# Overlap and reordering in the node-projection pass (split layer-norm scales, stores on the SP queue), routing constants hoisted, router bias added on VectorE

A Trainium2 kernel in raw Bass, reviewed for correctness before it was run.

## The reference

~~~python
import numpy as np
import jax
import jax.numpy as jnp
def _softmax(x, axis=-1):
    return jax.nn.softmax(x, axis=axis)
def _gelu(x):
    return jax.nn.gelu(x, approximate=True)
def _silu(x):
    return jax.nn.silu(x)
def _sigmoid(x):
    return jax.nn.sigmoid(x)
def _layernorm(x, axis=-1, eps=1e-05):
    m = jnp.mean(x, axis=axis, keepdims=True)
    v = jnp.var(x, axis=axis, keepdims=True)
    return (x - m) / jnp.sqrt(v + eps)
def _scatter_add(tgt, idx, src, axis=0):
    return tgt.at[idx].add(src)
def _segment_sum(src, seg, n):
    return jax.ops.segment_sum(src, seg, n)
kernel_name = 'mk_gnn_ffn_d1_gnn_r8_42f988'
def setup_inputs(seed: int=0):
    np.random.seed(seed)
    _w = jnp.asarray
    def _rec_inputs():
        import jax
        import jax.numpy as jnp
        _gk = jax.random.key(seed)
        x = -0.0006008 + 1.001 * jax.random.normal(jax.random.fold_in(_gk, 1), (6250, 256), jnp.float32)
        src = jax.random.randint(jax.random.fold_in(_gk, 2), (100000,), 0, 6250, jnp.int32)
        dst = jax.random.randint(jax.random.fold_in(_gk, 3), (100000,), 0, 6250, jnp.int32)
        _o = jnp.argsort(dst, stable=True)
        src = src[_o]
        dst = dst[_o]
        return (x, src, dst)
    x, src, dst = _rec_inputs()
    def _L0_gnn_setup():
        import jax, jax.numpy as jnp
        import numpy as np
        N_NODES = 1250
        key = jax.random.key(seed)
        k1, k2, k3, k4 = jax.random.split(key, 4)
        h = jax.random.normal(k1, (N_NODES, 256), dtype=jnp.float32)
        edge_index = jax.random.randint(k2, (2, 40000), 0, N_NODES, dtype=jnp.int64)
        W = jax.random.normal(k3, (256, 512), dtype=jnp.float32) * (1.0 / np.sqrt(512.0))
        b = jax.random.normal(k4, (256,), dtype=jnp.float32) * 0.01
        return {'h': h, 'edge_index': edge_index, 'W': W, 'b': b}
    _L0_gnn_all = _L0_gnn_setup()
    _L0_gnn_in = {k: v for k, v in _L0_gnn_all.items() if k in ('W', 'b')}
    del _L0_gnn_all
    def _L0_ffn_setup():
        import jax, jax.numpy as jnp
        import numpy as np
        E = 8
        K = 2
        D = 256
        H = 512
        DOUT = 256
        EPS = 1e-05
        key = jax.random.key(seed)
        ks = jax.random.split(key, 9)
        s = 0.02
        return {'x': jax.random.normal(ks[0], (4, 1024, D), jnp.float32), 'gamma': 1.0 + 0.05 * jax.random.normal(ks[1], (D,), jnp.float32), 'beta': 0.05 * jax.random.normal(ks[2], (D,), jnp.float32), 'Wr': 0.01 * jax.random.normal(ks[3], (D, E), jnp.float32), 'br': jnp.zeros((E,), jnp.float32), 'W1': s * jax.random.normal(ks[4], (E, D, H), jnp.float32), 'b1': s * jax.random.normal(ks[5], (E, H), jnp.float32), 'W2': s * jax.random.normal(ks[6], (E, H, DOUT), jnp.float32), 'b2': s * jax.random.normal(ks[7], (E, DOUT), jnp.float32)}
    _L0_ffn_all = _L0_ffn_setup()
    _L0_ffn_in = {k: v for k, v in _L0_ffn_all.items() if k in ('gamma', 'beta', 'Wr', 'br', 'W1', 'b1', 'W2', 'b2')}
    del _L0_ffn_all
    return {'x': x, 'src': src, 'dst': dst, 'L0_gnn_W': _L0_gnn_in['W'], 'L0_gnn_b': _L0_gnn_in['b'], 'L0_ffn_gamma': _L0_ffn_in['gamma'], 'L0_ffn_beta': _L0_ffn_in['beta'], 'L0_ffn_Wr': _L0_ffn_in['Wr'], 'L0_ffn_br': _L0_ffn_in['br'], 'L0_ffn_W1': _L0_ffn_in['W1'], 'L0_ffn_b1': _L0_ffn_in['b1'], 'L0_ffn_W2': _L0_ffn_in['W2'], 'L0_ffn_b2': _L0_ffn_in['b2']}
def reference(x, src, dst, L0_gnn_W, L0_gnn_b, L0_ffn_gamma, L0_ffn_beta, L0_ffn_Wr, L0_ffn_br, L0_ffn_W1, L0_ffn_b1, L0_ffn_W2, L0_ffn_b2):
    import jax
    import jax.numpy as jnp
    def _L0_gnn_ref(h, edge_index, W, b):
        import jax, jax.numpy as jnp
        import numpy as np
        N_NODES = 1250
        src, dst = (edge_index[0], edge_index[1])
        n = h.shape[0]
        msg_sum = jax.ops.segment_sum(h[src], dst, num_segments=n)
        deg = jax.ops.segment_sum(jnp.ones_like(src, dtype=h.dtype), dst, num_segments=n)
        agg = msg_sum / jnp.maximum(deg, 1.0)[:, None]
        h_total = jnp.concatenate([h, agg], axis=1)
        return h_total @ W.T + b
    def _L0_ffn_ref(x, gamma, beta, Wr, br, W1, b1, W2, b2):
        import jax, jax.numpy as jnp
        import numpy as np
        E = 8
        K = 2
        D = 256
        H = 512
        DOUT = 256
        EPS = 1e-05
        mu = jnp.mean(x, axis=-1, keepdims=True)
        var = jnp.mean(jnp.square(x - mu), axis=-1, keepdims=True)
        xn = (x - mu) * jax.lax.rsqrt(var + EPS) * gamma + beta
        logits = jnp.einsum('bsd,de->bse', xn, Wr) + br
        top_vals, top_idx = jax.lax.top_k(logits, K)
        w = jax.nn.softmax(top_vals, axis=-1)
        w_full = jnp.einsum('bsk,bske->bse', w, jax.nn.one_hot(top_idx, E, dtype=w.dtype))
        y = jnp.zeros(x.shape[:-1] + (DOUT,), x.dtype)
        for e in range(E):
            h = jax.nn.gelu(jnp.einsum('bsd,dh->bsh', xn, W1[e]) + b1[e], approximate=False)
            y_e = jnp.einsum('bsh,hd->bsd', h, W2[e]) + b2[e]
            y = y + y_e * w_full[..., e, None]
        return y
    edge_index = jnp.stack([src, dst])
    x = x + _L0_gnn_ref(_layernorm(x, axis=-1), edge_index, L0_gnn_W, L0_gnn_b)
    x = x + _L0_ffn_ref(_layernorm(x, axis=-1)[None], L0_ffn_gamma, L0_ffn_beta, L0_ffn_Wr, L0_ffn_br, L0_ffn_W1, L0_ffn_b1, L0_ffn_W2, L0_ffn_b2)[0]
    return x
_drawn_inputs = setup_inputs
def setup_inputs(seed=0):
    import zlib
    import numpy as np
    out = dict(_drawn_inputs(seed))
    spreads = {'L0_ffn_br': (0.0, 0.1)}
    factors = {'L0_gnn_b': 7.441,
     'L0_ffn_gamma': 7.443,
     'L0_ffn_beta': 6.444,
     'L0_ffn_b1': 8.0,
     'L0_ffn_b2': 5.237}
    for name, (base, spread) in spreads.items():
        noise = np.random.default_rng([zlib.crc32(name.encode()), seed]).standard_normal(out[name].shape)
        drawn = base * np.exp(spread * noise) if base else spread * noise
        out[name] = jnp.asarray(drawn.astype(out[name].dtype))
    for name, factor in factors.items():
        out[name] = (out[name] * factor).astype(out[name].dtype)
    return out
~~~

## The kernel before

This version passed the check below.

Parts that the change does not touch are left out, as marked.

~~~python
from contextlib import ExitStack
import concourse.bass as bass
from concourse import mybir
F32 = mybir.dt.float32
BF16 = mybir.dt.bfloat16
I32 = mybir.dt.int32
U32 = mybir.dt.uint32
ALU = mybir.AluOpType
ACT = mybir.ActivationFunctionType
AX_X = mybir.AxisListType.X
ds = bass.ds
P = 128
CREDIT = 16
EPS = 1e-5
class Event:
    def __init__(self, nc, name, per=1, credit_by=None):
        self.sem = nc.alloc_semaphore(name)
        self.per, self.done, self.credit = per, 0, 0
        if credit_by is not None:
            self.credit = per
            credit_by.sem_inc(self.sem, per)
    def inc(self, instruction):
        instruction.then_inc(self.sem, 1)
        self.done += 1
        return self.done
    def wait(self, engine, n=None, round=0, back=0, apart=False):
        n = self.per if n is None else n
        value = round * self.per + (n + self.credit - back * self.per)
        if apart and not isinstance(round, int):
            value = engine.to_reg(value)
            engine.wait_ge(self.sem, 1)
        engine.wait_ge(self.sem, value)
class Chain(Event):
    def begin(self, round=0):
        self.done, self.round = 0, round
    def then(self, engine, instruction, apart=False):
        n = self.inc(instruction)
        self.wait(engine, n, self.round, apart=apart)
        return n
    def end(self):
        assert self.done == self.per, (self.done, self.per)
def build(nc, x, src, dst, gnn_w, gnn_b, gamma, beta, wr, br, w1, b1, w2, b2, out):
    pe, dve, act, pool, sp = nc.tensor, nc.vector, nc.scalar, nc.gpsimd, nc.sync
    N, D = x.shape
    (E,) = src.shape
    X, _, H = w1.shape
    DO = w2.shape[2]
    DC = D // P
    HC = H // P
    NT = -(-N // P)
    ET = -(-E // P)
    TAIL = N - (NT - 1) * P
    B = 7
    NB = NT // B
    assert NT == B * NB and NB % 2 == 1 and D == 256 and DO == D and H == 512 and X == 8
    SPR = 17
    STEPS = SPR * NT
    assert STEPS >= ET + NT - 1
    HALF = 9
    SB = STEPS // B
    assert SB * B == STEPS and SB <= P
    TABLE = STEPS - NT + 1
    FIRSTS = ET - 1
    ROW = D + 4
    QUEUE = (NT + 1) * P
    IDLE = X * QUEUE
    TRASH = IDLE + P
    QROWS = TRASH + 2 * P
    QUEUE_TILES = (2 * N + X * (P - 1)) // P
    PAIRS = -(-QUEUE_TILES // 2)
    QT = 2 * PAIRS + 4
    OUT_ROWS = out.shape[0]
    assert OUT_ROWS >= N + P and OUT_ROWS >= NT * P
    def sb(name, shape, dt=F32):
        return nc.alloc_sbuf_tensor(name, shape, dt)
    g_rows = nc.dram_tensor("g_rows", (NT * P, D), F32).ap()
    src_tab = nc.dram_tensor("src_tab", (TABLE * P,), I32).ap()
    dst_tab = nc.dram_tensor("dst_tab", (TABLE * P,), I32).ap()
    queue = nc.dram_tensor("queue", (QROWS, ROW), F32).ap()
    w1_sb = sb("w1_sb", [P, X, DC, H])
    region = sb("region", [P, X * HC * DO])
    xall = sb("xall", [P, NT, D])
    GW = D + 1
# ... lines 84 to 86 left out
    pairbuf = sb("pairbuf", [P, 4, D])
    rowsb, trsb = pairbuf[:, 0:2, :], pairbuf[:, 2:4, :]
    wgt = sb("wgt", [P, 2 * DC, D])
    ident = sb("ident", [P, P])
    ones = sb("ones", [P, P])
    tri_b = sb("tri_b", [P, P], BF16)
    ones_b = sb("ones_b", [P, P], BF16)
    iota = sb("iota", [P, P])
    pcol = sb("pcol", [P, 1])
    pcol_i = sb("pcol_i", [P, 1], I32)
    gb_row = sb("gb_row", [1, D])
    n_row = sb("n_row", [1, STEPS], I32)
    mv = sb("mv", [P, B, 2])
    rstd = sb("rstd", [P, NT])
    nmr = sb("nmr", [P, NT])
    b1_col = sb("b1_col", [P, HC * X])
    beta_at = sb("beta_at", [P, DC, X * X])
    b1_sb = sb("b1_sb", [X, H])
    stats = sb("stats", [P, B, 6])
    sd = sb("sd", [P, B])
    idx_a = sb("idx_a", [P, HALF], I32)
    idx_b = sb("idx_b", [P, SPR - HALF], I32)
    wr_sb = sb("wr_sb", [P, DC, X])
    br_row = sb("br_row", [1, X])
    gam = sb("gam", [P, DC])
    bet = sb("bet", [P, DC])
    def at(base, offset, *shape):
        n = 1
        for s in shape:
            n *= s
        v = base[:, offset:offset + n]
        if len(shape) == 2:
            v = v.rearrange("p (a b) -> p a b", a=shape[0])
        return v, offset + n
    pay_flat = pay[:, :, :, :].rearrange("p a b c -> p (a b c)")
    fst_i, o = at(region, 0, FIRSTS)
    fst_f, o = at(region, o, FIRSTS)
    below, o = at(region, o, FIRSTS)
    passed, o = at(region, o, STEPS)
    tab_i, o = at(region, o, 2 * B, P)
    tab_f, o = at(region, o, 2 * B, P)
    fst_i, tab_i = fst_i.bitcast(I32), tab_i.bitcast(I32)
    RELW = STEPS + SPR
    assert o <= X * HC * DO - RELW
# ... lines 131 to 138 left out
    srcs, o = at(pay_flat, o, RELW)
    iota_i, srcs = iota_i.bitcast(I32), srcs.bitcast(I32)
    wg_sb, o = at(pay_flat, o, 2, 2 * D)
    assert o <= 2 * B * ROW
    pad_i = pairbuf[:, 0:4, :].rearrange("p a b -> p (a b)")[0:1, 0:8 * P].rearrange("p (a b) -> p a b", a=2).bitcast(I32)
    w1_flat = w1_sb[:, :, :, :].rearrange("p e c h -> p (e c h)")
    stage = [at(w1_flat, k * B * D, B, D)[0] for k in range(2)]
    LATE = -(-2 * B * D // (DC * H))
    psum = [nc.alloc_psum_tensor(f"psum{n}", [P, 512], F32) for n in range(8)]
    def sem(name):
        return nc.alloc_semaphore(name)
# ... lines 150 to 160 left out
    act.dma_start(dst_tab[0:E], dst[:]).then_inc(s_edges, 16)
    act.dma_start(fst_i[0:1, :], dst[P:E:P].unsqueeze(0), allow_slow_non_contiguous=True).then_inc(s_fst, 16)
    act.dma_start(wg_sb[:, :, :], gnn_w.rearrange("(o p) i -> p o i", p=P)).then_inc(s_gw, 16)
    act.dma_start(gb_row[:, :], gnn_b.unsqueeze(0)).then_inc(s_small, 16)
    act.dma_start(gam[:, :], gamma.rearrange("(c p) -> p c", p=P), allow_slow_non_contiguous=True).then_inc(s_small, 16)
    act.dma_start(bet[:, :], beta.rearrange("(c p) -> p c", p=P), allow_slow_non_contiguous=True).then_inc(s_small, 16)
    act.dma_start(wr_sb[:, :, :], wr.rearrange("(c p) e -> p c e", p=P)).then_inc(s_small, 16)
    act.dma_start(br_row[:, :], br.unsqueeze(0)).then_inc(s_small, 16)
    act.dma_start(b1_sb[:, :], b1).then_inc(s_small, 16)
    pool.iota(iota_i, [[1, STEPS]], channel_multiplier=0)
# ... lines 171 to 174 left out
    PADN = TABLE * P - E
    dve.memset(pad_i[:, 0, :], 0)
    t_pad = c_dve.inc(dve.memset(pad_i[:, 1, :], 2 * NT * P))
    c_dve.wait(sp, t_pad)
    sp.dma_start(src_tab[E:E + PADN].unsqueeze(0), pad_i[:, 0, 0:PADN]).then_inc(s_edges, 16)
    sp.dma_start(dst_tab[E:E + PADN].unsqueeze(0), pad_i[:, 1, 0:PADN]).then_inc(s_edges, 16)
    t_tail = c_dve.inc(dve.memset(xall[96:P, NT - 1, :], 0.0))
    dve.memset(ones[:, :], 1.0)
    dve.memset(ones_b[:, :], 1.0)
    c_pool.wait(dve, t_iota)
    dve.tensor_copy(iota[:, :], iota_i[:, 0:P])
    dve.tensor_copy(iota_f, iota_i)
    c_dve.then(dve, dve.tensor_copy(pcol[:, :], pcol_i[:, :]))
    dve.tensor_scalar(ident[:, :], iota[:, :], pcol[:, 0:1], None, ALU.is_equal)
    bound = sb("bound", [P, 1])
    dve.tensor_scalar(bound[:, :], pcol[:, :], float(P), float(P), ALU.mult, ALU.add)
    t_const = c_dve.inc(dve.tensor_scalar(tri_b[:, :], iota[:, :], pcol[:, 0:1], None, ALU.is_gt))
    s_x, s_tail = [sem("s_x0"), sem("s_x1")], sem("s_tail")
    for b in range(NB):
        if b == 1:
# ... lines 195 to 199 left out
        sp.dma_start(xall[:, t0:t1, :], x[t0 * P:t1 * P, :].rearrange("(t p) d -> p t d", p=P)).then_inc(s_x[b % 2], 16)
    for e in range(LATE, X):
        sp.dma_start(w1_sb[:, e, :, :], w1[e].rearrange("(c p) h -> p c h", p=P)).then_inc(s_w1, 16)
    c_dve.wait(pe, t_const)
    pe.wait_ge(s_gw, 16)
    for c in range(2 * DC):
        for o_ in range(2):
            i = pe.transpose(psum[4 + c // 2][:, (c % 2) * D + o_ * P:(c % 2) * D + (o_ + 1) * P],
                             wg_sb[:, o_, c * P:(c + 1) * P], ident[:, :])
    t = c_pe.inc(i)
    c_pe.wait(dve, t)
    for g in range(DC):
        i = dve.tensor_copy(wgt[:, 2 * g:2 * g + 2, :].rearrange("p a b -> p (a b)"), psum[4 + g][:, :])
    t_wgt = c_dve.inc(i)
    ln = Chain(nc, "ln_dve", per=5)
    ln_sd = Event(nc, "ln_sd")
    def tile_stats(b, j):
        return dve.bn_stats(stats[:, j, :], xall[:, ds(b * B + j, 1), :].rearrange("p a d -> p (a d)"))
    def scales(b, stats_done):
        ln.begin(b)
        ln.then(dve, stats_done, apart=True)
        for j in range(B):
            i = dve.bn_aggr(mv[:, j, :], stats[:, j, :])
        ln.then(dve, i)
        t = ln.inc(dve.tensor_scalar(sd[:, :], mv[:, :, 1], EPS, None, ALU.add))
        ln.wait(act, t, b)
        ln_sd.inc(act.activation(sd[:, :], sd[:, :], ACT.Sqrt))
        ln_sd.wait(dve, 1, b)
        r = rstd[:, ds(b * B, B)]
        ln.then(dve, dve.reciprocal(r, sd[:, :]))
        ln.inc(dve.scalar_tensor_tensor(nmr[:, ds(b * B, B)], mv[:, :, 0], -1.0, r, ALU.mult, ALU.mult))
        ln.end()
    dve.wait_ge(s_fst, 16)
    t_fst = c_dve.inc(dve.tensor_copy(fst_f[0:1, :], fst_i[0:1, :]))
    c_dve.wait(pe, t_fst)
    pe.matmul(psum[0][0:NT, 0:512], ones[0:1, 0:NT], fst_f[0:1, 0:512], start=True, stop=True)
    t = c_pe.inc(pe.matmul(psum[1][0:NT, 0:FIRSTS - 512], ones[0:1, 0:NT], fst_f[0:1, 512:FIRSTS], start=True, stop=True))
    c_pe.wait(dve, t)
    c_dve.wait(dve, t_const)
    dve.tensor_scalar(below[0:NT, 0:512], psum[0][0:NT, 0:512], bound[0:NT, 0:1], None, ALU.is_lt)
    c_dve.then(dve, dve.tensor_scalar(below[0:NT, 512:FIRSTS], psum[1][0:NT, 0:FIRSTS - 512], bound[0:NT, 0:1], None, ALU.is_lt))
    key = sb("key", [P, 1])
    c_dve.then(dve, dve.tensor_reduce(key[0:NT, :], below[0:NT, :], AX_X, ALU.add))
    c_dve.then(dve, dve.tensor_tensor(key[0:NT, :], key[0:NT, :], pcol[0:NT, :], ALU.add))
    t = c_dve.inc(dve.tensor_scalar(passed[0:NT, :], iota_f[0:NT, :], key[0:NT, 0:1], None, ALU.is_gt))
    dve.wait_ge(s_tail, 16)
    dve.wait_ge(s_x[0], 16)
    for j in range(B):
        i = tile_stats(0, j)
    scales(0, i)
    c_dve.wait(pe, t)
    pe.matmul(psum[0][0:1, 0:512], ones[0:NT, 0:1], passed[0:NT, 0:512], start=True, stop=True)
    pe.matmul(psum[1][0:1, 0:STEPS - 512], ones[0:NT, 0:1], passed[0:NT, 512:STEPS], start=True, stop=True)
    for b in range(B):
        m = pe.matmul(psum[2][0:SB, b:b + 1], passed[0:NT, b * SB:(b + 1) * SB], ones[0:NT, 0:1], start=True, stop=True)
    t = c_pe.inc(m)
    c_pe.wait(dve, t)
    last = float(NT - 1)
    dve.tensor_scalar(n_row[0:1, 0:512], psum[0][0:1, 0:512], last, None, ALU.min)
    t_nrow = c_dve.inc(dve.tensor_scalar(n_row[0:1, 512:STEPS], psum[1][0:1, 0:STEPS - 512], last, None, ALU.min))
    n_col, step_col, e_col, e_idx = sb("n_col", [P, B]), sb("step_col", [P, B]), sb("e_col", [P, B]), sb("e_idx", [P, B], I32)
    c_pool.wait(dve, t_step)
    dve.tensor_copy(step_col[:, :], step_i[:, :])
    c_dve.then(dve, dve.tensor_scalar(n_col[0:SB, :], psum[2][0:SB, 0:B], last, None, ALU.min))
    c_dve.then(dve, dve.tensor_tensor(e_col[0:SB, :], step_col[0:SB, :], n_col[0:SB, :], ALU.subtract))
    t = c_dve.inc(dve.tensor_copy(e_idx[0:SB, :], e_col[0:SB, :]))
    t_ncol = c_dve.inc(dve.tensor_scalar(n_col[0:SB, :], n_col[0:SB, :], float(P), None, ALU.mult))
    c_dve.wait(pool, t)
    pool.wait_ge(s_edges, 64)
    s_tab = sem("s_tab")
    for k, tab in enumerate((src_tab, dst_tab)):
        tiles = tab.rearrange("(a b) -> a b", b=P)
        for b in range(B):
            pool.indirect_dma_start(tab_i[0:SB, k * B + b, :], None, tiles,
                                    bass.IndirectOffsetOnAxis(e_idx[0:SB, b:b + 1], 0)).then_inc(s_tab, 16)
    pool.wait_ge(s_tab, 16 * 2 * B)
    c_dve.wait(pool, t_ncol)
    c_pool.then(pool, pool.tensor_copy(tab_f[0:SB, :, :], tab_i[0:SB, :, :]))
    t_tabf = c_pool.inc(pool.tensor_tensor(tab_f[0:SB, B:2 * B, :], tab_f[0:SB, B:2 * B, :],
                                           n_col[0:SB, :].unsqueeze(2).broadcast_to([SB, B, P]), ALU.subtract))
    s_g = [sem("s_g0"), sem("s_g1")]
    n_h = Event(nc, "n_h", 2 * B)
    n_tr = Event(nc, "n_tr", 2 * B)
    n_cp = Event(nc, "n_cp", 2 * B)
    n_mm = Event(nc, "n_mm", 2 * B)
    n_g = Event(nc, "n_g", 2 * B)
    for ev, eng in ((n_cp, dve), (n_mm, pe), (n_g, act)):
        ev.credit = 2
        eng.sem_inc(ev.sem, 2)
    for k in range(2):
        act.sem_inc(s_g[k], CREDIT)
    def tile_h(r, s, t):
        if t >= 2:
            n_tr.wait(act, s - 1, r)
        n_h.inc(act.activation(rowsb[:, s % 2, :], xall[:, ds(r * (2 * B) + s, 1), :].rearrange("p a d -> p (a d)"), ACT.Identity,
                               bias=nmr[:, ds(r * (2 * B) + s, 1)], scale=rstd[:, ds(r * (2 * B) + s, 1)]))
    def tile_transpose(r, s):
        n_h.wait(pe, s + 1, r)
        n_cp.wait(pe, s - 1, r)
        for c in range(DC):
            i = pe.transpose(psum[s % 2][:, c * P:(c + 1) * P], rowsb[:, s % 2, c * P:(c + 1) * P], ident[:, :])
        n_tr.inc(i)
        n_tr.wait(dve, s + 1, r)
        n_mm.wait(dve, s - 1, r)
        n_cp.inc(dve.tensor_copy(trsb[:, s % 2, :], psum[s % 2][:, 0:D]))
    def tile_product(r, s):
        n_cp.wait(pe, s + 1, r)
        n_g.wait(pe, s - 1, r)
        for c in range(DC):
            i = pe.matmul(psum[2 + s % 2][:, 0:D], trsb[:, s % 2, c * P:(c + 1) * P], wgt[:, DC + c, :],
                          start=(c == 0), stop=(c == DC - 1))
        n_mm.inc(i)
    def norm(r, half, last=False):
        b = r * 2 + half
        for j in range(B):
            s = half * B + j
            if not last or j + 2 < B:
                tile_h(r, s + 2, 2)
            if not last or j + 1 < B:
                tile_transpose(r, s + 1)
            tile_product(r, s)
            if not last:
                if j == 0:
                    dve.wait_ge(s_x[1 - half], r * 16 + 16 * (half + 1))
                for q in range(3 * j, min(3 * j + 3, B)):
                    last_stats = tile_stats(b + 1, q)
                if j == 3:
                    scales(b + 1, last_stats)
                if j == B - 3:
                    ln.wait(act, None, b + 1)
            if j == 0:
                act.wait_ge(s_g[half], r * 16 + CREDIT)
            n_mm.wait(act, s + 1, r)
            n_g.inc(act.copy(stage[half][:, j, :], psum[2 + s % 2][:, 0:D]))
        n_g.wait(act, s + 1, r)
        act.dma_start(g_rows[ds(b * (B * P), B * P), :].rearrange("(t p) d -> p t d", p=P), stage[half]).then_inc(s_g[half], 16)
    c_dve.wait(pe, t_wgt)
    dve.wait_ge(s_edges, 64)
    act.wait_ge(s_edges, 64)
    ln.wait(act, None, 0)
    tile_h(0, 0, 0)
    tile_h(0, 1, 1)
    tile_transpose(0, 0)
    with nc.Fori(0, NB // 2) as r:
        norm(r, 0)
        norm(r, 1)
    c_pool.wait(pe, t_tabf)
    groups = [(0, 4), (4, B)]
    for k in range(2):
        for g, (lo, hi) in enumerate(groups):
            for b in range(lo, hi):
                i = pe.transpose(psum[4 + 2 * k + g][:, (b - lo) * SB:(b - lo + 1) * SB], tab_f[0:SB, k * B + b, :], ident[0:SB, 0:SB])
    t = c_pe.inc(i)
    norm(NB // 2, 0, last=True)
    c_pe.wait(dve, t)
    dve.memset(rel[:, STEPS:RELW], -1.0)
# ... lines 356 to 370 left out
    own_add = Event(nc, "own_add", credit_by=dve)
    got = [sem(f"got{k}") for k in range(SPR)]
    BANKS = 4
    def one_hot(out_t, first, n):
        return dve.tensor_tensor(out_t, iota[:, :].unsqueeze(1).broadcast_to([P, n, P]),
                                 rel[:, ds(first, n)].unsqueeze(2).broadcast_to([P, n, P]), ALU.is_equal)
    c_dve.wait(dve, t_rel)
    t_ones = c_dve.inc(dve.memset(grow[:, :, D:GW], 1.0))
# ... lines 379 to 384 left out
    c_dve.wait(pe, t_ones)
    c_dve.wait(pool, t_rel)
    pool.wait_ge(s_g[0], 16 * (NB // 2 + 1) + CREDIT)
    pool.wait_ge(s_g[1], 16 * (NB // 2) + CREDIT)
    sp.wait_ge(s_g[0], 16 * (NB // 2 + 1) + CREDIT)
    sp.wait_ge(s_g[1], 16 * (NB // 2) + CREDIT)
    s_w1_late = sem("s_w1_late")
    for e in range(LATE):
        sp.dma_start(w1_sb[:, e, :, :], w1[e].rearrange("(c p) h -> p c h", p=P)).then_inc(s_w1_late, 16)
    pe.wait_ge(s_w1, 16 * (X - LATE))
    pe.wait_ge(s_small, 16 * 6)
    dve.wait_ge(s_small, 16 * 6)
    c_dve.then(dve, dve.memset(beta_at[:, :, :], 0.0))
    for c in range(DC):
        i = dve.tensor_copy(beta_at[:, c, 0:X * X:X + 1], bet[:, c:c + 1].broadcast_to([P, X]))
    t = c_dve.inc(i)
    c_dve.wait(pe, t)
    for c in range(DC):
        pe.matmul(psum[6][0:1, 0:X], bet[:, c:c + 1], wr_sb[:, c, :], start=(c == 0), stop=False)
    pe.matmul(psum[6][0:1, 0:X], ones[0:1, 0:1], br_row[0:1, :], start=False, stop=True)
    for e in [*range(LATE, X), *range(LATE)]:
        if e == 0:
            pe.wait_ge(s_w1_late, 16 * LATE)
        for c in range(DC):
            i = pe.matmul(psum[7][0:X, :], beta_at[:, c, e * X:(e + 1) * X], w1_sb[:, e, c, :],
                          start=(e == LATE and c == 0), stop=(e == LATE - 1 and c == DC - 1))
    t = c_pe.inc(i)
    c_pe.wait(dve, t)
    dve.tensor_copy(br_row[0:1, :], psum[6][0:1, 0:X])
    for c in range(DC):
        dve.tensor_scalar(wr_sb[:, c, :], wr_sb[:, c, :], gam[:, c:c + 1], None, ALU.mult)
    t_b1 = c_dve.inc(dve.tensor_tensor(b1_sb[:, :], b1_sb[:, :], psum[7][0:X, :], ALU.add))
    c_dve.wait(pe, t_b1)
    for k in range(HC):
        i = pe.transpose(psum[6][:, P + k * X:P + (k + 1) * X], b1_sb[:, k * P:(k + 1) * P], ident[0:X, 0:X])
    t = c_pe.inc(i)
    c_pe.wait(act, t)
    act.copy(b1_col[:, :], psum[6][:, P:P + HC * X])
    window_of = [dve.alloc_register(f"window{k}") for k in range(SPR)]
    with nc.Fori(0, NT) as r:
        first = r * SPR
        hot_a_free, hot_b_free = HALF, SPR
        dve.load(window_of, n_row[0:1, ds(first, SPR)])
        step_mm.wait(dve, hot_b_free, r, back=1)
        hot_b_up.inc(one_hot(hot_b, first + HALF, SPR - HALF))
        own_h.inc(act.activation(rowsb[:, 0, :], xall[:, ds(r, 1), :].rearrange("p a d -> p (a d)"), ACT.Identity,
                                 bias=nmr[:, ds(r, 1)], scale=rstd[:, ds(r, 1)]))
        for k in range(SPR):
            if k in (0, HALF):
                (idx_a_up if k < HALF else idx_b_up).wait(pool, 1, r)
            step_mm.wait(pool, k + 1, r, back=1, apart=True)
            idx = idx_a[:, k:k + 1] if k < HALF else idx_b[:, k - HALF:k - HALF + 1]
            pool.indirect_dma_start(grow[:, k, 0:D], None, g_rows, bass.IndirectOffsetOnAxis(idx, 0)).then_inc(got[k], 16)
            bank = psum[k % BANKS]
            pe.wait_ge(got[k], r * 16 + 16)
# ... lines 440 to 454 left out
            else:
                step_add.wait(dve, SPR, r, back=1)
            step_add.inc(dve.tensor_tensor(sums, sums, bank[:, 0:GW], ALU.add))
            if k == 2:
                own_h.wait(pe, 1, r)
                for c in range(DC):
                    i = pe.transpose(psum[4][:, c * P:(c + 1) * P], rowsb[:, 0, c * P:(c + 1) * P], ident[:, :])
                own_tr.inc(i)
                own_tr.wait(act, 1, r)
                own_cp.inc(act.copy(trsb[:, 0, :], psum[4][:, 0:D]))
            if k == 6:
                own_cp.wait(pe, 1, r)
                own_add.wait(pe, 1, r, back=1)
                for c in range(DC):
                    pe.matmul(psum[5][:, 0:D], trsb[:, 0, c * P:(c + 1) * P], wgt[:, c, :], start=(c == 0), stop=False)
                own_mm.inc(pe.matmul(psum[5][:, 0:D], ones[0:1, :], gb_row[0:1, :], start=False, stop=True))
            if k == HALF - 1:
                step_mm.wait(dve, HALF, r)
                hot_a_up.inc(one_hot(hot_a, first + SPR, HALF))
                step_mm.wait(act, HALF, r)
                idx_a_up.inc(act.copy(idx_a[:, :], srcs[:, ds(first + SPR, HALF)]))
            if k == HALF:
                own_mm.wait(dve, 1, r)
                xt = xall[:, ds(r, 1), :].rearrange("p a d -> p (a d)")
                own_add.inc(dve.tensor_tensor(xt, xt, psum[5][:, 0:D], ALU.add))
        step_mm.wait(act, SPR, r)
        idx_b_up.inc(act.copy(idx_b[:, :], srcs[:, ds(first + SPR + HALF, SPR - HALF)]))
    s_w2 = sem("s_w2")
    step_mm.wait(sp, SPR, NT - 1)
    step_add.wait(sp, SPR, NT - 1)
    hot_a_up.wait(sp, 1, NT)
    for e in range(X):
        sp.dma_start(w2_sb[:, e, :, :], w2[e].rearrange("(k p) o -> p k o", p=P)).then_inc(s_w2, 16)
    rdeg = sb("rdeg", [P, NT])
    valid = sb("valid", [P, NT])
    tok = sb("tok", [P, NT])
    trash = sb("trash", [P, 2, NT])
    tok_i = sb("tok_i", [P, NT], I32)
    carry = sb("carry", [P, X])
    qbase = sb("qbase", [P, X])
    qbase_i = sb("qbase_i", [P, X], I32)
    s_out = sem("s_out")
    c_pool2 = Chain(nc, "c_pool2")
    c_pool2.begin()
    pool.iota(tok_i[:, :], [[P, NT]], channel_multiplier=1)
    t = c_pool2.inc(pool.iota(qbase_i[:, :], [[QUEUE, X]], channel_multiplier=0))
    c_pool2.wait(dve, t)
    c2 = Chain(nc, "c2")
    c2.begin()
    step_add.wait(dve, SPR, NT - 1)
    dve.tensor_copy(tok[:, :], tok_i[:, :])
    dve.tensor_copy(qbase[:, :], qbase_i[:, :])
    c2.then(dve, dve.tensor_scalar(rdeg[:, :], acc3[:, :, D:GW].rearrange("p a o -> p (a o)"), 1.0, None, ALU.max))
    c2.then(dve, dve.reciprocal(rdeg[:, :], rdeg[:, :]))
    dve.tensor_copy(carry[:, :], qbase[:, :])
    c2.then(dve, dve.tensor_scalar(valid[:, :], tok[:, :], float(N), None, ALU.is_lt))
    c2.then(dve, dve.tensor_scalar(trash[:, 1, :], valid[:, :], -1.0, 1.0, ALU.mult, ALU.add))
    c2.then(dve, dve.tensor_scalar(bound[:, :], pcol[:, :], float(TRASH), None, ALU.add))
    c2.then(dve, dve.tensor_scalar(trash[:, 0, :], trash[:, 1, :], bound[:, 0:1], None, ALU.mult))
    t_rt = c2.then(dve, dve.scalar_tensor_tensor(trash[:, 1, :], trash[:, 1, :], float(P), trash[:, 0, :], ALU.mult, ALU.add))
    zero = sb("zero", [P, D])
    t_zero = c2.inc(dve.memset(zero[:, :], 0.0))
    c2.wait(sp, t_zero)
    sp.dma_start(out[NT * P:NT * P + P, :], zero[:, :]).then_inc(s_out, 16)
    c2.wait(act, t_rt)
    small = sb("small", [P, 8, B])
    u1, sd2, rr, nm, dif, ex, wa, wb = (small[:, n, :] for n in range(8))
    lg = sb("lg", [P, B, X])
    top = sb("top", [P, B, X])
    topi = sb("topi", [P, B, X], U32)
    e12 = sb("e12", [P, B, 2])
    pick = sb("pick", [P, 2, B, X])
    both = sb("both", [P, B, X], BF16)
    both_f = sb("both_f", [P, B, X])
    rank = sb("rank", [P, B, X])
    prod = sb("prod", [P, 2, B, X])
    slot = sb("slot", [P, 2, B])
    BUFS = 3
    assert NB % BUFS == 1
    slot_i = sb("slot_i", [P, BUFS, 2, B], I32)
    total = sb("total", [P, X])
    payload = [pay[:, 0, :, :], pay[:, 1, :, :], at(acc, 0, B, ROW)[0]]
    assert B * ROW <= 2 * B * GW
    g_st = Chain(nc, "g_st", per=7)
    g_sq = Event(nc, "g_sq")
    g_xh = Event(nc, "g_xh", credit_by=act)
    g_tx = Event(nc, "g_tx", B)
    g_xt = Event(nc, "g_xt", B)
    g_lg = Event(nc, "g_lg", B)
    g_ex = Event(nc, "g_ex")
    g_rk = Event(nc, "g_rk")
    s_sc = [sem(f"s_sc{k}") for k in range(BUFS)]
    g_sent = Event(nc, "g_sent")
    SCATTERS = 16 * 2 * B
    ch = Chain(nc, "router_dve", per=18)
    def features(b, buf):
        g_st.begin(b)
        tile = lambda v, j: v[:, ds(b * B + j, 1), :].rearrange("p a d -> p (a d)")
        for j in range(B):
# ... lines 554 to 556 left out
        g_st.wait(sp, t, b)
        sp.dma_start(out[ds(b * (B * P), B * P), :].rearrange("(t p) d -> p t d", p=P), xall[:, ds(b * B, B), :]).then_inc(s_out, 16)
        for j in range(B):
            i = dve.bn_stats(stats[:, j, :], tile(xall, j))
        g_st.then(dve, i, apart=True)
        for j in range(B):
            i = dve.bn_aggr(mv[:, j, :], stats[:, j, :])
        g_st.then(dve, i)
        mean, var = mv[:, :, 0], mv[:, :, 1]
        g_st.then(dve, dve.tensor_scalar(u1, var, EPS, EPS, ALU.add, ALU.mult))
        t = g_st.inc(dve.tensor_tensor(u1, u1, var, ALU.add))
        g_st.wait(act, t, b)
        g_sq.inc(act.activation(sd2, u1, ACT.Sqrt))
        g_xh.wait(dve, 1, b, back=1)
        g_sq.wait(dve, 1, b)
        g_st.then(dve, dve.reciprocal(rr, sd2))
        t = g_st.inc(dve.scalar_tensor_tensor(nm, mean, -1.0, rr, ALU.mult, ALU.mult))
        g_st.end()
        g_st.wait(act, t, b)
        g_sent.wait(act, 1, b, back=BUFS)
# ... lines 577 to 579 left out
    def logits(b, buf):
        g_xh.wait(pe, 1, b)
        for j in range(B + 1):
            if j < B:
                if j >= 2:
                    g_xt.wait(pe, j - 1, b)
                for c in range(DC):
                    i = pe.transpose(psum[j % 2][:, c * P:(c + 1) * P], payload[buf][:, j, c * P:(c + 1) * P], ident[:, :])
                g_tx.inc(i)
                g_tx.wait(act, j + 1, b)
                if j >= 2:
                    g_lg.wait(act, j - 1, b)
                g_xt.inc(act.copy(trsb[:, j % 2, :], psum[j % 2][:, 0:D]))
            if j >= 1:
                q = j - 1
                g_xt.wait(pe, q + 1, b)
                cols = psum[4][:, q * X:(q + 1) * X]
                for c in range(DC):
                    pe.matmul(cols, trsb[:, q % 2, c * P:(c + 1) * P], wr_sb[:, c, :], start=(c == 0), stop=False)
                g_lg.inc(pe.matmul(cols, ones[0:1, :], br_row[0:1, :], start=False, stop=True))
    def route(b, buf):
        ch.begin(b)
        g_lg.wait(dve, B, b)
        ch.then(dve, dve.tensor_copy(lg[:, :, :].rearrange("p a b -> p (a b)"), psum[4][:, 0:B * X]), apart=True)
        for j in range(B):
            i = dve.max(top[:, j, :], lg[:, j, :])
        ch.then(dve, i, apart=True)
        t = ch.inc(dve.tensor_tensor(dif, top[:, :, 1], top[:, :, 0], ALU.subtract))
        ch.wait(act, t, b)
        g_ex.inc(act.activation(ex, dif, ACT.Exp))
        for j in range(B):
            i = dve.max_index(topi[:, j, :], top[:, j, :], lg[:, j, :])
        ch.then(dve, i)
        ch.then(dve, dve.tensor_copy(e12[:, :, :], topi[:, :, 0:2]))
        for s in range(2):
            i = dve.tensor_tensor(pick[:, s, :, :], iota[:, 0:X].unsqueeze(1).broadcast_to([P, B, X]),
                                  e12[:, :, s:s + 1].broadcast_to([P, B, X]), ALU.is_equal)
        ch.then(dve, i)
        ch.then(dve, dve.tensor_tensor(both_f[:, :, :], pick[:, 0, :, :], pick[:, 1, :, :], ALU.add))
        vb = valid[:, ds(b * B, B)]
        t = ch.inc(dve.tensor_tensor(both[:, :, :], both_f[:, :, :], vb.unsqueeze(2).broadcast_to([P, B, X]), ALU.mult))
        ch.wait(pe, t, b)
        rk = psum[5][:, 0:B * X].rearrange("p (a b) -> p a b", a=B)
        pe.matmul(rk, tri_b[:, :], both[:, :, :], start=True, stop=True)
        for j in range(B - 1):
            pe.matmul(rk[:, j + 1:B, :], ones_b[:, :], both[:, j:j + 1, :].broadcast_to([P, B - 1 - j, X]),
                      start=False, stop=True, skip_group_check=True)
        g_rk.inc(pe.matmul(psum[6][:, 0:B * X].rearrange("p (a b) -> p a b", a=B), ones_b[:, :], both[:, :, :], start=True, stop=True))
        g_ex.wait(dve, 1, b)
        ch.then(dve, dve.tensor_scalar(wa, ex, 1.0, None, ALU.add))
        ch.then(dve, dve.reciprocal(wa, wa))
        ch.then(dve, dve.tensor_tensor(wb, ex, wa, ALU.mult), apart=True)
        rows = payload[buf]
        dve.tensor_copy(rows[:, :, D:D + 1], tok[:, ds(b * B, B)].unsqueeze(2))
        dve.tensor_copy(rows[:, :, D + 1:D + 2], e12[:, :, 0:1])
        dve.tensor_tensor(rows[:, :, D + 2:D + 3], wa.unsqueeze(2), wb.unsqueeze(2), ALU.subtract)
        dve.tensor_copy(rows[:, :, D + 3:D + 4], wb.unsqueeze(2))
        g_rk.wait(dve, 1, b)
        ch.then(dve, dve.tensor_tensor(rank[:, :, :], rk, carry[:, :].unsqueeze(1).broadcast_to([P, B, X]), ALU.add))
        for s in range(2):
            i = dve.tensor_tensor(prod[:, s, :, :], rank[:, :, :], pick[:, s, :, :], ALU.mult)
# ... lines 641 to 643 left out
        t = ch.inc(dve.tensor_tensor(slot_i[:, buf, :, :], slot[:, :, :], trash[:, :, ds(b * B, B)], ALU.add))
        ch.wait(pool, t, b)
        g_xh.wait(pool, 1, b, apart=True)
        for j in range(B):
            for s in range(2):
# ... lines 649 to 691 left out
    s_b2 = sem("s_b2")
    sp.dma_start(b2_bc, b2.unsqueeze(0).broadcast_to([P, X, DO])).then_inc(s_b2, 16)
    c3 = Chain(nc, "c3")
    c3.begin()
# ... lines 696 to 744 left out
    XT, HID, Y = (0, 1), (2, 3), (6, 7)
    def load_rows(j, par):
        row = sp.value_load(off_i[0:1, ds(j, 1)], min_val=0, max_val=IDLE)
        sp.dma_start(qrow[par], queue[ds(row, P), :]).then_inc(s_ld[par], 16)
    def rows_t(j, par, loads):
        pe.wait_ge(s_ld[par], loads)
        for c in range(DC):
# ... lines 752 to 754 left out
        f_xt.inc(dve.tensor_tensor(xt[par].rearrange("p (c t) -> p c t", c=DC), psum[XT[par]][:, 0:D].rearrange("p (c t) -> p c t", c=DC),
                                   gam[:, :].unsqueeze(2).broadcast_to([P, DC, P]), ALU.mult))
    def weights(j, par, loads):
        dve.wait_ge(s_ld[par], loads)
        dve.tensor_copy(tokens[:, ds(j, 1)], qrow[par][:, D:D + 1])
# ... lines 760 to 762 left out
        f_w.inc(dve.tensor_scalar(wcol[:, ds(j, 1)], wcol[:, ds(j, 1)], qrow[par][:, D + 3:D + 4], None, ALU.add))
    def copy_w1(j, par):
        expert = act.value_load(ew_i[0:1, ds(j, 1)], min_val=0, max_val=X - 1)
        f_wc.inc(act.copy(w1_now[par], w1_sb[:, ds(expert, 1), :, :].rearrange("p a c h -> p (a c) h")))
    def layer1(j, par):
        f_wc.wait(pe, 1, j)
        f_xt.wait(pe, 1, j)
# ... lines 770 to 780 left out
        f_ge.inc(i)
    def next_load(j, par, after):
        f_w.wait(sp, 1, after)
        f_tx.wait(sp, 1, after, apart=True)
        load_rows(j, par)
    load_rows(0, 0)
    load_rows(1, 1)
    g_xt.wait(pe, B, NB - 1)
    g_rk.wait(pe, 1, NB - 1)
    ch.wait(pe, None, NB - 1)
    dve.wait_ge(s_b2, 16)
    for j in range(2):
# ... lines 793 to 797 left out
    pe.wait_ge(s_w2, 16 * X)
    pool.wait_ge(s_out, 16 * (NB + 1))
    with nc.Fori(0, PAIRS) as r:
        for par in range(2):
# ... lines 802 to 820 left out
            f_ys.inc(dve.tensor_scalar(ysb[par], ysb[par], wcol[:, ds(j, 1)], None, ALU.mult))
            f_ys.wait(pool, 1, j, apart=True)
            pool.indirect_dma_start(out, bass.IndirectOffsetOnAxis(tok_idx[:, par:par + 1], 0), ysb[par], None,
                                    compute_op=ALU.add).then_inc(s_add, 16)
            pool.wait_ge(s_add, r * 32 + 16 * (par + 1))
            pool.sem_inc(f_sa.sem, 1)
    sp.wait_ge(s_ld[0], 16 * (PAIRS + 2))
    sp.wait_ge(s_ld[1], 16 * (PAIRS + 2))
    sp.wait_ge(s_add, 16 * 2 * PAIRS)
    sp.wait_ge(s_out, 16 * (NB + 1))
_INS = ['x', 'src', 'dst', 'L0_gnn_W', 'L0_gnn_b', 'L0_ffn_gamma', 'L0_ffn_beta', 'L0_ffn_Wr', 'L0_ffn_br',
        'L0_ffn_W1', 'L0_ffn_b1', 'L0_ffn_W2', 'L0_ffn_b2']
def kernel(**inputs):
# ... lines 834 to 839 left out
    for name in _INS:
        a = _np.ascontiguousarray(inputs[name])
        arrays[f"in_{name}_dram"] = a
        args.append(nc.dram_tensor(f"in_{name}_dram", a.shape, _mybir.dt.from_np(a.dtype), kind="ExternalInput").ap())
    n, d = inputs['x'].shape
    rows = (-(-n // P) + 1) * P
    args.append(nc.dram_tensor("out_dram", (rows, d), _mybir.dt.float32, kind="ExternalOutput").ap())
# ... lines 847 to 850 left out
~~~

## The change

The change shortens the serial stretches around the projection and routing phases. The layer-norm scale chain is spread over three steps of the tile loop, so VectorE does not stall on ScalarE's square root, and the `g_rows` stores are issued from SP instead of ScalarE. The token, validity, trash and queue-base constants and the zero fill of the last output rows are prepared before the projection loop. The router bias is broadcast once to all partitions in `br_bc` and added while the logits are evacuated, which removes one matmul per tile.

~~~diff
--- before.py
+++ after.py
@@ -107,8 +107,9 @@
     idx_a = sb("idx_a", [P, HALF], I32)
     idx_b = sb("idx_b", [P, SPR - HALF], I32)
     wr_sb = sb("wr_sb", [P, DC, X])
     br_row = sb("br_row", [1, X])
+    br_bc = sb("br_bc", [P, X])
     gam = sb("gam", [P, DC])
     bet = sb("bet", [P, DC])
     def at(base, offset, *shape):
         n = 1
@@ -214,22 +215,26 @@
     ln = Chain(nc, "ln_dve", per=5)
     ln_sd = Event(nc, "ln_sd")
     def tile_stats(b, j):
         return dve.bn_stats(stats[:, j, :], xall[:, ds(b * B + j, 1), :].rearrange("p a d -> p (a d)"))
-    def scales(b, stats_done):
-        ln.begin(b)
-        ln.then(dve, stats_done, apart=True)
-        for j in range(B):
-            i = dve.bn_aggr(mv[:, j, :], stats[:, j, :])
-        ln.then(dve, i)
-        t = ln.inc(dve.tensor_scalar(sd[:, :], mv[:, :, 1], EPS, None, ALU.add))
-        ln.wait(act, t, b)
-        ln_sd.inc(act.activation(sd[:, :], sd[:, :], ACT.Sqrt))
-        ln_sd.wait(dve, 1, b)
+    def scales(b, stats_done, part=None):
         r = rstd[:, ds(b * B, B)]
-        ln.then(dve, dve.reciprocal(r, sd[:, :]))
-        ln.inc(dve.scalar_tensor_tensor(nmr[:, ds(b * B, B)], mv[:, :, 0], -1.0, r, ALU.mult, ALU.mult))
-        ln.end()
+        if part in (None, 0):
+            ln.begin(b)
+            ln.then(dve, stats_done, apart=True)
+            for j in range(B):
+                i = dve.bn_aggr(mv[:, j, :], stats[:, j, :])
+            ln.then(dve, i)
+            t = ln.inc(dve.tensor_scalar(sd[:, :], mv[:, :, 1], EPS, None, ALU.add))
+            ln.wait(act, t, b)
+            ln_sd.inc(act.activation(sd[:, :], sd[:, :], ACT.Sqrt))
+        if part in (None, 1):
+            ln_sd.wait(dve, 1, b)
+            ln.inc(dve.reciprocal(r, sd[:, :]))
+        if part in (None, 2):
+            ln.wait(dve, 4, b)
+            ln.inc(dve.scalar_tensor_tensor(nmr[:, ds(b * B, B)], mv[:, :, 0], -1.0, r, ALU.mult, ALU.mult))
+            ln.end()
     dve.wait_ge(s_fst, 16)
     t_fst = c_dve.inc(dve.tensor_copy(fst_f[0:1, :], fst_i[0:1, :]))
     c_dve.wait(pe, t_fst)
     pe.matmul(psum[0][0:NT, 0:512], ones[0:1, 0:NT], fst_f[0:1, 0:512], start=True, stop=True)
@@ -276,8 +281,37 @@
     c_dve.wait(pool, t_ncol)
     c_pool.then(pool, pool.tensor_copy(tab_f[0:SB, :, :], tab_i[0:SB, :, :]))
     t_tabf = c_pool.inc(pool.tensor_tensor(tab_f[0:SB, B:2 * B, :], tab_f[0:SB, B:2 * B, :],
                                            n_col[0:SB, :].unsqueeze(2).broadcast_to([SB, B, P]), ALU.subtract))
+    rdeg = sb("rdeg", [P, NT])
+    valid = sb("valid", [P, NT])
+    tok = sb("tok", [P, NT])
+    trash = sb("trash", [P, 2, NT])
+    tok_i = sb("tok_i", [P, NT], I32)
+    carry = sb("carry", [P, X])
+    qbase = sb("qbase", [P, X])
+    qbase_i = sb("qbase_i", [P, X], I32)
+    s_out = sem("s_out")
+    c_pool2 = Chain(nc, "c_pool2")
+    c_pool2.begin()
+    pool.iota(tok_i[:, :], [[P, NT]], channel_multiplier=1)
+    t = c_pool2.inc(pool.iota(qbase_i[:, :], [[QUEUE, X]], channel_multiplier=0))
+    c_pool2.wait(dve, t)
+    c2 = Chain(nc, "c2")
+    c2.begin()
+    dve.tensor_copy(tok[:, :], tok_i[:, :])
+    t = c2.inc(dve.tensor_copy(qbase[:, :], qbase_i[:, :]))
+    c2.wait(dve, t)
+    dve.tensor_copy(carry[:, :], qbase[:, :])
+    c2.then(dve, dve.tensor_scalar(valid[:, :], tok[:, :], float(N), None, ALU.is_lt))
+    c2.then(dve, dve.tensor_scalar(trash[:, 1, :], valid[:, :], -1.0, 1.0, ALU.mult, ALU.add))
+    c2.then(dve, dve.tensor_scalar(bound[:, :], pcol[:, :], float(TRASH), None, ALU.add))
+    c2.then(dve, dve.tensor_scalar(trash[:, 0, :], trash[:, 1, :], bound[:, 0:1], None, ALU.mult))
+    t_rt = c2.then(dve, dve.scalar_tensor_tensor(trash[:, 1, :], trash[:, 1, :], float(P), trash[:, 0, :], ALU.mult, ALU.add))
+    zero = sb("zero", [P, D])
+    t_zero = c2.inc(dve.memset(zero[:, :], 0.0))
+    c2.wait(sp, t_zero)
+    sp.dma_start(out[NT * P:NT * P + P, :], zero[:, :]).then_inc(s_out, 16)
     s_g = [sem("s_g0"), sem("s_g1")]
     n_h = Event(nc, "n_h", 2 * B)
     n_tr = Event(nc, "n_tr", 2 * B)
     n_cp = Event(nc, "n_cp", 2 * B)
@@ -322,18 +356,18 @@
                 if j == 0:
                     dve.wait_ge(s_x[1 - half], r * 16 + 16 * (half + 1))
                 for q in range(3 * j, min(3 * j + 3, B)):
                     last_stats = tile_stats(b + 1, q)
-                if j == 3:
-                    scales(b + 1, last_stats)
+                if 2 <= j <= 4:
+                    scales(b + 1, last_stats, j - 2)
                 if j == B - 3:
                     ln.wait(act, None, b + 1)
             if j == 0:
                 act.wait_ge(s_g[half], r * 16 + CREDIT)
             n_mm.wait(act, s + 1, r)
             n_g.inc(act.copy(stage[half][:, j, :], psum[2 + s % 2][:, 0:D]))
-        n_g.wait(act, s + 1, r)
-        act.dma_start(g_rows[ds(b * (B * P), B * P), :].rearrange("(t p) d -> p t d", p=P), stage[half]).then_inc(s_g[half], 16)
+        n_g.wait(sp, s + 1, r)
+        sp.dma_start(g_rows[ds(b * (B * P), B * P), :].rearrange("(t p) d -> p t d", p=P), stage[half]).then_inc(s_g[half], 16)
     c_dve.wait(pe, t_wgt)
     dve.wait_ge(s_edges, 64)
     act.wait_ge(s_edges, 64)
     ln.wait(act, None, 0)
@@ -399,19 +433,19 @@
         i = dve.tensor_copy(beta_at[:, c, 0:X * X:X + 1], bet[:, c:c + 1].broadcast_to([P, X]))
     t = c_dve.inc(i)
     c_dve.wait(pe, t)
     for c in range(DC):
-        pe.matmul(psum[6][0:1, 0:X], bet[:, c:c + 1], wr_sb[:, c, :], start=(c == 0), stop=False)
-    pe.matmul(psum[6][0:1, 0:X], ones[0:1, 0:1], br_row[0:1, :], start=False, stop=True)
+        pe.matmul(psum[6][:, 0:X], bet[:, c:c + 1].broadcast_to([P, P]), wr_sb[:, c, :], start=(c == 0), stop=False)
+    pe.matmul(psum[6][:, 0:X], ones[0:1, :], br_row[0:1, :], start=False, stop=True)
     for e in [*range(LATE, X), *range(LATE)]:
         if e == 0:
             pe.wait_ge(s_w1_late, 16 * LATE)
         for c in range(DC):
             i = pe.matmul(psum[7][0:X, :], beta_at[:, c, e * X:(e + 1) * X], w1_sb[:, e, c, :],
                           start=(e == LATE and c == 0), stop=(e == LATE - 1 and c == DC - 1))
     t = c_pe.inc(i)
     c_pe.wait(dve, t)
-    dve.tensor_copy(br_row[0:1, :], psum[6][0:1, 0:X])
+    dve.tensor_copy(br_bc[:, :], psum[6][:, 0:X])
     for c in range(DC):
         dve.tensor_scalar(wr_sb[:, c, :], wr_sb[:, c, :], gam[:, c:c + 1], None, ALU.mult)
     t_b1 = c_dve.inc(dve.tensor_tensor(b1_sb[:, :], b1_sb[:, :], psum[7][0:X, :], ALU.add))
     c_dve.wait(pe, t_b1)
@@ -484,40 +518,11 @@
     step_add.wait(sp, SPR, NT - 1)
     hot_a_up.wait(sp, 1, NT)
     for e in range(X):
         sp.dma_start(w2_sb[:, e, :, :], w2[e].rearrange("(k p) o -> p k o", p=P)).then_inc(s_w2, 16)
-    rdeg = sb("rdeg", [P, NT])
-    valid = sb("valid", [P, NT])
-    tok = sb("tok", [P, NT])
-    trash = sb("trash", [P, 2, NT])
-    tok_i = sb("tok_i", [P, NT], I32)
-    carry = sb("carry", [P, X])
-    qbase = sb("qbase", [P, X])
-    qbase_i = sb("qbase_i", [P, X], I32)
-    s_out = sem("s_out")
-    c_pool2 = Chain(nc, "c_pool2")
-    c_pool2.begin()
-    pool.iota(tok_i[:, :], [[P, NT]], channel_multiplier=1)
-    t = c_pool2.inc(pool.iota(qbase_i[:, :], [[QUEUE, X]], channel_multiplier=0))
-    c_pool2.wait(dve, t)
-    c2 = Chain(nc, "c2")
-    c2.begin()
     step_add.wait(dve, SPR, NT - 1)
-    dve.tensor_copy(tok[:, :], tok_i[:, :])
-    dve.tensor_copy(qbase[:, :], qbase_i[:, :])
     c2.then(dve, dve.tensor_scalar(rdeg[:, :], acc3[:, :, D:GW].rearrange("p a o -> p (a o)"), 1.0, None, ALU.max))
     c2.then(dve, dve.reciprocal(rdeg[:, :], rdeg[:, :]))
-    dve.tensor_copy(carry[:, :], qbase[:, :])
-    c2.then(dve, dve.tensor_scalar(valid[:, :], tok[:, :], float(N), None, ALU.is_lt))
-    c2.then(dve, dve.tensor_scalar(trash[:, 1, :], valid[:, :], -1.0, 1.0, ALU.mult, ALU.add))
-    c2.then(dve, dve.tensor_scalar(bound[:, :], pcol[:, :], float(TRASH), None, ALU.add))
-    c2.then(dve, dve.tensor_scalar(trash[:, 0, :], trash[:, 1, :], bound[:, 0:1], None, ALU.mult))
-    t_rt = c2.then(dve, dve.scalar_tensor_tensor(trash[:, 1, :], trash[:, 1, :], float(P), trash[:, 0, :], ALU.mult, ALU.add))
-    zero = sb("zero", [P, D])
-    t_zero = c2.inc(dve.memset(zero[:, :], 0.0))
-    c2.wait(sp, t_zero)
-    sp.dma_start(out[NT * P:NT * P + P, :], zero[:, :]).then_inc(s_out, 16)
-    c2.wait(act, t_rt)
     small = sb("small", [P, 8, B])
     u1, sd2, rr, nm, dif, ex, wa, wb = (small[:, n, :] for n in range(8))
     lg = sb("lg", [P, B, X])
     top = sb("top", [P, B, X])
@@ -594,14 +599,15 @@
                 q = j - 1
                 g_xt.wait(pe, q + 1, b)
                 cols = psum[4][:, q * X:(q + 1) * X]
                 for c in range(DC):
-                    pe.matmul(cols, trsb[:, q % 2, c * P:(c + 1) * P], wr_sb[:, c, :], start=(c == 0), stop=False)
-                g_lg.inc(pe.matmul(cols, ones[0:1, :], br_row[0:1, :], start=False, stop=True))
+                    i = pe.matmul(cols, trsb[:, q % 2, c * P:(c + 1) * P], wr_sb[:, c, :], start=(c == 0), stop=(c == DC - 1))
+                g_lg.inc(i)
     def route(b, buf):
         ch.begin(b)
         g_lg.wait(dve, B, b)
-        ch.then(dve, dve.tensor_copy(lg[:, :, :].rearrange("p a b -> p (a b)"), psum[4][:, 0:B * X]), apart=True)
+        ch.then(dve, dve.tensor_tensor(lg[:, :, :], psum[4][:, 0:B * X].rearrange("p (a b) -> p a b", a=B),
+                                       br_bc[:, :].unsqueeze(1).broadcast_to([P, B, X]), ALU.add), apart=True)
         for j in range(B):
             i = dve.max(top[:, j, :], lg[:, j, :])
         ch.then(dve, i, apart=True)
         t = ch.inc(dve.tensor_tensor(dif, top[:, :, 1], top[:, :, 0], ALU.subtract))
~~~

## The check

The check is the build for the chip, then a run in the instruction-level simulator with its race detector on. The run must end, and the outputs must be finite and agree with the reference within bounds. The ways it can end:

A. it passes
B. a data race: two accesses to the same memory (SBUF, PSUM or DRAM) that nothing orders, a PSUM bank conflict among them
C. a semaphore race: a wait that different increments can meet, or an increment or clear that is not ordered with a wait and can change what the wait sees
D. deadlock or hang: instructions wait on each other for ever, whether the build finds the cycle, the simulator stops, or the run times out
E. NaN or inf turns up in an output or on the way
F. wrong values: finite, but they differ from the reference by more than the check allows
G. a read of memory that was never written or still holds another tile's data, or an access out of bounds
H. the build refuses the kernel: no space, an operand or instruction that the hardware rules do not allow, or a check of the builder such as low-precision accumulation
I. the chip stops the program with an error

## The review, before the run

**Split `scales`.** With B = 7, `range(3 * j, min(3 * j + 3, B))` gives tiles 0–2, 3–5 and 6 at j = 0, 1, 2. `last_stats` is therefore tile 6 when part 0 runs at j = 2. The increments per round are stats 1, aggregate 2, `sd` 3, reciprocal 4 and `nmr` 5, which matches `per=5` and `ln.end()`. `ln.wait(dve, 4, b)` replaces the wait that was inside `then`.

`sd` goes DVE → ACT through `ln.wait(act, t, b)` and ACT → DVE through `ln_sd.wait(dve, 1, b)`. `mv` has no other writer between parts 0 and 2. ACT's full wait stays at j = 4, after part 2 is emitted, and the next batch's first `tile_h` comes at j = 5.

**Deadlock in the split.** At j = 2 ACT blocks on `ln` 3. DVE needs the transpose of tile s+1, whose `tile_h` ACT issued one step earlier, and product s−1. Product s−1 needs s−2 real `n_g` copies, and ACT has already issued s. At j = 4 the same count holds. No cycle.

**Stores on SP.** `n_g.wait(sp, s + 1, r)` waits for 14r + s + 3 including the credit of 2. In the tail (r = 3, s = 6) that is 51, exactly 42 + 7 + 2.

ACT refills `stage[half]` only after `act.wait_ge(s_g[half], r * 16 + CREDIT)`, so the store of the previous round has landed. The ACT credit on `s_g` is ordered before any SP increment through the ACT copies and `n_g`. Final totals are 16 + 64 = 80 and 16 + 48 = 64, as pool and SP expect. The late `w1` loads over `stage` still follow those waits. SP's earlier visible waits do not depend on this loop.

**Hoisted constants.** Pool reaches the iotas after work that needs only earlier DVE results and DMAs, so `c_pool2.wait(dve, t)` cannot close a cycle. `c2` counts 1 for `qbase`, 2–6 up to `trash`, 7 for `zero`. After the gather loop it continues with 8 and 9 for `rdeg`, still in round 0. `c2.wait(dve, t)` covers `tok` and `qbase` before `valid` and `carry`.

`bound` is overwritten earlier now; its readers, the two `below` compares, finished under `c_dve.then`. `t` is reassigned before its next use. `s_out` still totals 16·(NB + 1), and the zero rows 6272–6399 are disjoint from the tile stores.

**Removed `c2.wait(act, t_rt)`.** This deserves the least trust, because lines 554–556 are not shown. The visible ACT work in `features` waits on `g_st`, which DVE increments after `rdeg` is complete in its own stream. ACT's write into the `acc` alias (`payload[2]`) comes in batch 2, also behind `g_st`. The other `c2` results precede the `ln` waits ACT already passed. An ACT read of `rdeg` ahead of `g_st` would be exposed. None of the router events would fit such a step, and multiply-and-add with `xall` suits one DVE instruction.

**Router bias.** The stationary operand `bet[:, c:c + 1].broadcast_to([P, P])` gives `psum[6][m, x] = Σ bet·wr` in every row, and `ones[0:1, :]` adds `br`. It is computed before `wr_sb` is scaled by `gam`. The group's first matmul has `start`, and the zero region described in the Trainium skill's PSUM page covers all four quadrants written.

DVE copies `br_bc` before `t_b1`, and PE waits for `t_b1` before it transposes into bank 6 again. Later DVE reads of `br_bc` are ordered by the `step_mm` waits. The old write already hit this bank at partition 0, so a conflict with the table reads would have shown before.

In `route` the add has one PSUM and one SBUF input. `ch` stays at 18 and `g_lg` at B per batch. The addition order changes only fp32 rounding.

**Space.** Only `br_bc` is new, 32 bytes per partition. SBUF is well filled, so this is a small build risk, as is the zero-step stationary operand.

Chances: A 88, B 4, C 1, D 2, E 0.5, F 1.5, G 0.5, H 2, I 0.5.
Forecast: A

## The result

The version passed the check.

## Which parts matter

Each of these was run through the same check:

- the change without its part at lines 403 to 404 (from `pe.matmul(psum[6][0:1, 0:X], bet[:, c:c + 1], wr_sb[:, c, :], start=(c`) of the kernel before: gave wrong values ("output 0 (6250, 256): relative error 6.395e-01 (under 2e-2 is asked for); farthest at (5124, 211): -2.788480758666992 for 1.9608242511749268")
- the change without its part at lines 413 to 519 (from `dve.tensor_copy(br_row[0:1, :], psum[6][0:1, 0:X])`) of the kernel before: was refused by the build ("ValueError: Tensor name 'rdeg' already used (TensorDebugInfo(tensor_name='rdeg', format='NC', shape=VecI64([128, 49]))) /   line 882, in kernel: build(nc, *args) /   line 522, in build: rdeg = sb("rdeg", [P, NT])")

## Why

**Router bias.** `pe.matmul(psum[6][:, 0:X], bet[:, c:c + 1].broadcast_to([P, P]), wr_sb[:, c, :], ...)` puts the same sum over `bet` and `wr_sb` in all 128 output rows. `ones[0:1, :]` then adds `br_row` to all of them, so `dve.tensor_copy(br_bc[:, :], psum[6][:, 0:X])` reads only rows that this group wrote.

A run decides this place. With the old one-row matmuls kept, the outcome was "relative error 6.395e-01 (under 2e-2 is asked for)". Only partition 0 then held the bias. The table transposes into `psum[4 + 2 * k + g]` had filled columns 0 to 475 of bank 6 on 128 partitions (k = 1, g = 0, four blocks of SB = 119). Leftover table numbers in the other 127 rows would explain why the values were finite and wrong. That explanation is inferred from the code.

**Use of `br_bc`.** In `route` the add takes one input from PSUM and one from SBUF, which the Trainium skill's PSUM page allows for a VectorE instruction. `g_lg.inc(i)` now sits on the matmul with `c == DC - 1`, the last of each two-matmul group. So `g_lg.wait(dve, B, b)` still covers all seven tiles.

**Split scales.** Tile 6 gets its statistics at j = 2, where part 0 starts. `ln` reaches 3 at `sd`, 4 at the reciprocal and 5 at `nmr`, matching `per=5`. `ln.wait(dve, 4, b)` replaces the wait that used to follow the reciprocal. ScalarE waits for the full count at j = 4, and the next batch's scales are first read at j = 5. Without that wait, `tile_h` could read unfinished scales (not run).

**Stores on SP.** `n_g.wait(sp, s + 1, r)` holds the store until the batch's seventh copy. In the last batch this is 42 + 7 + 2 = 51. ScalarE refills `stage[half]` only after `act.wait_ge(s_g[half], r * 16 + CREDIT)`. The totals of 80 and 64 are the ones that pool and SP wait for. Leaving the wait on ScalarE while SP issued the store would have let SP read a half-filled stage (not run).

**Hoisted constants.** Before, the `c2.then` on `rdeg` also covered the copies into `tok` and `qbase`. With `rdeg` left behind, the new `t = c2.inc(...)` and `c2.wait(dve, t)` do that work. Dropping them would leave a read after write on one engine with no wait (not run). `c2` counts to 7 before the projection loop and to 9 at the second `rdeg` step. A second `c2.begin()` there would have made those waits already met (not run).

**What is not settled.** The other partial run stopped at "Tensor name 'rdeg' already used", because the hoisted block and the old one both stayed. It says nothing about the `br_bc` copy or the ordering of the constants. `c2.wait(act, t_rt)` is gone. The pass shows that the detector found nothing unordered without it, but not which line does the ordering. No run isolates the split scales or the SP stores.

## On a chip

The build accepted the fp32 stationary operand with step zero and the simulator computed it as intended, but nothing shown measures such an operand on a chip. The pass also says nothing about whether the moved stores and split scales save time.

## The review in hindsight

The forecast was right. What decided it was counting: `ln` up to 5 over three trips with the reader at j = 5, `n_g` at 51 in the tail, `s_g` at 80 and 64, and `c2` running on to 8 and 9. It also worked out that the broadcast `bet` column yields the bias in every row, which the run with the old matmuls confirms is needed.

Two closures were thinner than the rest. For bank 6 it argued that "The old write already hit this bank at partition 0, so a conflict with the table reads would have shown before". The new write covers four quadrants instead of one, so precedent alone speaks for quadrant 0, and the table reads are in lines not shown. `c_dve.wait(pe, t_ones)`, with `t_ones` raised after `c_dve.wait(dve, t_rel)`, was the line to quote, though the reads that `t_rel` stands for are among the lines left out (356 to 370). For the removed `c2.wait(act, t_rt)` it reasoned in part from what "suits one DVE instruction". That is a guess, though the review marked the place as its least trusted.

## What to carry to other kernels

When a per-row constant is widened from one partition to all, check that its producer fills every partition the new copy reads. Older data in the same PSUM bank can turn the gap into finite wrong values, which is the likely reading of the partial run. When code is hoisted out of a chain of waits, look for results that an instruction left behind used to cover: the skill's VectorE page says that consecutive instructions on that engine do not make a read after write safe. When a DMA moves to another queue, put the wait for its source on the new queue, check whether later work on the old queue relied on the old wait, and recount the totals that later readers wait for.
